# A change to a kernel

A Trainium2 kernel in raw Bass. Each change is traced through the code before it is run; then its result is given, and at the end why.

## The inputs

From the reference program:

~~~python
kernel_name = 'mk_decoder_preln_d2_seqx_r8_d50dd4'
~~~

The reference program's inputs, by name, type and shape:

~~~text
x: float32 [1, 1024, 128]
ctx_768: float32 [1, 6404, 96]
L0_attn_Wq: float32 [16, 128, 64]
L0_attn_Wk: float32 [16, 128, 64]
L0_attn_Wv: float32 [16, 128, 64]
L0_attn_Wp: float32 [1024, 128]
L0_attn_bp: float32 [128]
L0_xattn_Wq: float32 [128, 1024]
L0_xattn_Wk: float32 [96, 1024]
L0_xattn_Wv: float32 [96, 1024]
L0_xattn_Wo: float32 [1024, 128]
L0_xattn_bo: float32 [128]
L0_ffn_gate_w: float32 [128, 8]
L0_ffn_gate_b: float32 [8]
L0_ffn_sh_w1: float32 [128, 512]
L0_ffn_sh_b1: float32 [512]
L0_ffn_sh_w2: float32 [512, 128]
L0_ffn_sh_b2: float32 [128]
L0_ffn_ew1: float32 [8, 128, 512]
L0_ffn_eb1: float32 [8, 512]
L0_ffn_ew2: float32 [8, 512, 128]
L0_ffn_eb2: float32 [8, 128]
L1_attn_Wq: float32 [128, 128]
L1_attn_Wkv: float32 [128, 128]
L1_attn_Wout: float32 [128, 128]
L1_attn_bout: float32 [128]
L1_xattn_Wq: float32 [128, 512]
L1_xattn_Wk: float32 [96, 512]
L1_xattn_Wv: float32 [96, 512]
L1_xattn_Wo: float32 [512, 128]
L1_xattn_bo: float32 [128]
L1_ffn_Wg: float32 [128, 8]
L1_ffn_gamma: float32 [8, 128]
L1_ffn_beta: float32 [8, 128]
L1_ffn_W1: float32 [8, 128, 512]
L1_ffn_b1: float32 [8, 512]
L1_ffn_W2: float32 [8, 512, 128]
L1_ffn_b2: float32 [8, 128]
~~~

## The kernel

This version passes the check below. Parts that the changes do not touch are left out, as marked.

~~~python
from contextlib import ExitStack
import numpy as np
import concourse.bass as bass
from concourse import mybir
F32 = mybir.dt.float32
F32R = mybir.dt.float32r
ALU = mybir.AluOpType
ACT = mybir.ActivationFunctionType
AX = mybir.AxisListType
P = 128
N = 1024
D = 128
NT = N // P
# ... lines 14 to 16 left out
class Schedule:
    def __init__(self, keys, packed):
# ... lines 19 to 22 left out
        self.wide = wide = keys > N
        self.bufs = 6 if wide else 8
        self.groups = -(-self.tiles // 2)
        final = self.groups - 1
        self.alt = self.chunks - 4 if wide else 0
# ... lines 28 to 32 left out
        if wide:
            self.side[1][0, 0] = ("Q", 1)
            for c in self.order:
                first = min(g for (g, _), unit in zip(self.places[1], self.maxima[1]) if unit[2] == c)
                if first:
                    self.side[1][first - 1, 0] = ("K", c)
                else:
                    self.side[0][final - 1, 0] = ("K", c)
            for half, jobs in enumerate(([("V", c) for c in range(self.chunks)] + [("Q", 0)], [])):
                g = 2
                for job in [("D", 1 - half), ("YA", 1 - half), ("YB", 1 - half)] + jobs:
# ... lines 44 to 47 left out
        elif packed:
            for half in range(2):
                self.side[half] = {(2, 0): ("D", 1 - half), (2, 1): ("YA", 1 - half), (3, 0): ("YB", 1 - half),
                                   (3, 1): ("M", 1 - half)}
        else:
            self.side[0] = {(0, 0): ("Q", 0), (0, 1): ("K", 0), (1, 0): ("K", 1), (1, 1): ("D", 1), (2, 0): ("YA", 1),
                            (2, 1): ("YB", 1), (3, 0): ("Q", 1), (3, 1): ("M", 1)}
            self.side[1] = {(0, 0): ("V", 0), (1, 0): ("V", 1), (1, 1): ("D", 0), (2, 0): ("YA", 0), (2, 1): ("YB", 0),
# ... lines 56 to 82 left out
    def of_next(self, job):
        return job[0] in ("Q", "K", "V") or job == ("M", 0)
    def job(self, p, job, end=False):
        return len(self.lead) + p * len(self.jobs) + (self.jobs_at_end if end else self.jobs).index(job)
# ... lines 87 to 98 left out
class Pair:
    def __init__(self, p, par, hp):
        self.p, self.par, self.hp = p, par, hp
        self.first = isinstance(p, int) and p == 0
    def next(self):
        return Pair(self.p + 1, 1 - self.par, self.hp + self.par)
    def back(self):
        return Pair(self.p - 1, 1 - self.par, self.hp - (1 - self.par))
def pair_at(p):
    return Pair(p, p % 2, p // 2)
def over_pairs(eng, pairs, period):
    period(pair_at(0), False)
# ... lines 111 to 113 left out
    period(pair_at(pairs - 1), True)
def attention(nc, held, name, pairs, keys, X, ident, w, bias, xt, src=None, C=P, src_in=None, packed=None,
              scale=0.125):
    plan = Schedule(keys, packed is not None)
    TILES, CHUNKS, STEPS, ALT = plan.tiles, plan.chunks, plan.steps, plan.alt
    BUFS, GROUPS = plan.bufs, plan.groups
    ALT_KEYS = TILES * P - ALT * CHUNK
    ALT_END = keys - ALT * CHUNK
    with ExitStack() as ctx:
        def sb(n, shape, dt=F32):
            return ctx.enter_context(nc.sbuf_tensor(f"{name}_{n}", shape, dt))
        def sem(n):
            return held.enter_context(nc.semaphore(f"{name}_{n}"))
        if packed is None:
            if ALT:
                KHM, KLM = sb("KHM", [P, ALT * CHUNK], F32R), sb("KLM", [P, ALT * CHUNK], F32R)
            KHA = [sb(f"KHA{i}", [P, ALT_KEYS], F32R) for i in range(2)]
# ... lines 131 to 137 stand in the diff
            QS = [sb(f"QS{i}", [P, N], F32R) for i in range(2)]
        V = [sb(f"V{i}", [P, TILES, P]) for i in range(2)]
        PR = [sb(f"PR{i}", [P, 2, HALF]) for i in range(BUFS)]
        SH = [sb(f"SH{i}", [P, HALF], F32R) for i in range(2)]
        ONE = sb("ONE", [P, P], F32R)
        NM = sb("NM", [P, 4, 2, 64])
        MX = sb("MX", [P, 4, 2, plan.columns])
        OT = sb("OT", [P, HALF])
        RDEN = sb("RDEN", [P, 8])
        WO = sb("WO", [P, D])
        ones = sb("ones", [P, 2])
        BIAS = sb("BIAS", [P, D])
        def psum(n, banks):
            return ctx.enter_context(nc.psum_tensor(f"{name}_{n}", [P, 512 * banks], F32))
        S = [psum(f"S{i}", 2) for i in range(2)]
        XB = psum("XB", 2)
        O = psum("O", 1)
        SIDE = psum("SIDE", 1)
        filled, bias_in, bias_added = sem("filled"), sem("bias_in"), sem("bias_added")
        wq_in, wk_in, wv_in, wo_in = [sem(n) for n in ("wq_in", "wk_in", "wv_in", "wo_in")]
        kq_in = [sem(f"kq_in{i}") for i in range(2)]
        side_done, side_act, side_free = sem("side_done"), sem("side_act"), sem("side_free")
        x_done, x_free, shift_ready = sem("x_done"), sem("x_free"), sem("shift_ready")
        s_done, p_done, pv_done, evac = sem("s_done"), sem("p_done"), sem("pv_done"), sem("evac")
        summed, v_copied, v_made, v_taken = [sem(n) for n in ("summed", "v_copied", "v_made", "v_taken")]
        ROWS = [slice(0, 64), slice(64, 128)]
        LAST = pair_at(pairs - 1)
        FILLS = 5 + (4 if packed is None and TILES * P > keys else 0 if packed is None else 12)
        def high_parts(pair, job, end):
            if pair is None:
                return QK_LEAD.index(job) + 1
            return len(QK_LEAD) + pair.p * len(QK_JOBS) + (QK_END if end else QK_JOBS).index(job) + 1
        def number(pair, job, end):
            return plan.lead.index(job) if pair is None else plan.job(pair.p, job, end)
        def of_pair(pair, job):
            if pair is None:
                return pair_at(0)
            if plan.of_next(job):
# ... lines 176 to 182 stand in the diff
        def maxima_at(half, group, place, end):
            if end and half == 1:
                return []
            return [i for i, at in enumerate(plan.places[half]) if at == (group, place)]
        def steps_of(group):
            return range(2 * group, min(2 * group + 2, TILES))
        LEAD = [("side", ("Q", 0)), ("side", ("K", 0)), ("side", ("Q", 1)), ("V", 0)] if packed is None else []
        for c in range(CHUNKS):
            mine = [("max", i) for i, unit in enumerate(plan.maxima[0]) if unit[2] == c]
            LEAD += mine[:2]
# ... lines 193 to 198 stand in the diff
        plan.lead = [job for kind, job in LEAD if kind == "side"]
# ... lines 200 to 205 stand in the diff
            return KHM, KLM, c * CHUNK
        def q_at(par, half):
            return QH[2 * par + half], QL[2 * par + half]
        def lead_bank(i):
            return (XB, *S)[i % 3]
        with nc.Block() as block:
            @block.sync
            def _(sp):
                sp.dma_start(BIAS[:], bias.partition_broadcast(P)).then_inc(bias_in, 16)
                def load_q(p):
# ... lines 216 to 223 stand in the diff
                    for h in range(2):
                        rows = slice(64 * h, 64 * h + 24)
                        sp.dma_start(KS[pair.par][rows, :].bitcast(F32), packed["k"][2 * pair.p + h, :, :])\
                          .then_inc(kq_in[pair.par], 16)
                        sp.dma_start(QS[pair.par][rows, :].bitcast(F32), packed["q"][2 * pair.p + h, :, :])\
                          .then_inc(kq_in[pair.par], 16)
# ... lines 230 to 236 stand in the diff
                load_o(0)
                def period(pair, two_more):
                    if packed is not None:
                        if not pair.first:
                            sp.wait_ge(s_done, plan.step(pair.p, 0, 0))
                        load_packed(pair.next())
                    elif pair.first:
                        sp.wait_ge(side_done, plan.lead.index(("Q", 1)) + 1)
# ... lines 245 to 252 stand in the diff
                    if not pair.first:
                        sp.wait_ge(side_done, plan.job(pair.p, ("YB", 1)) + 1)
                        load_o(pair.p)
                    if packed is None and two_more:
                        if not plan.wide:
# ... lines 258 to 264 stand in the diff
                            sp.wait_ge(side_done, plan.job(pair.p, ("K", plan.order[-1])) + 1)
                            load_k(pair.p + 2)
                period(pair_at(0), True)
                if pairs > 4:
                    with sp.Fori(0, (pairs - 4) // 2) as it:
                        period(Pair(1 + 2 * it, 1, it), True)
                        period(Pair(2 + 2 * it, 0, it + 1), True)
                period(pair_at(pairs - 3), True)
                period(pair_at(pairs - 2), False)
                sp.wait_ge(side_done, plan.job(pairs - 1, ("YB", 1), True) + 1)
                load_o(pairs - 1)
            @block.gpsimd
            def _(pool):
# ... lines 278 to 293 left out
                if packed is not None:
                    for i in range(2):
                        fill(KS[i][:].bitcast(F32), 0.0)
                        fill(QS[i][:].bitcast(F32), 0.0)
                        fill(V[i][:], 0.0)
                        fill(V[i][:, :, 32:33], 1.0)
                        fill(V[i][:, :, 96:97], 1.0)
# ... lines 301 to 303 left out
                def add(pair, half, t):
# ... lines 305 to 310 left out
                    if t == 1:
                        if not pair.first:
                            if half == 0:
                                pool.wait_ge(side_done, plan.job(pair.p - 1, ("D", 0)) + 1)
                            else:
                                pool.wait_ge(side_done, plan.job(pair.p, ("D", 1)) + 1)
# ... lines 317 to 321 left out
                def copy_v(pair):
                    for h in range(2):
                        pool.tensor_copy(V[pair.par][:, :, 64 * h:64 * h + 8],
                                         packed["v"][:, :, bass.ds(16 * pair.p + 8 * h, 8)]).then_inc(v_copied, 1)
                if packed is not None:
                    copy_v(pair_at(0))
                def period(pair, end):
                    if packed is not None:
                        if not end:
                            if not pair.first:
                                pool.wait_ge(pv_done, plan.step(pair.p, 0, 0))
                            copy_v(pair.next())
                        return
                    for half in range(2):
                        for t in range(TILES):
                            add(pair, half, t)
                over_pairs(pool, pairs, period)
# ... lines 339 to 345 stand in the diff
                    act.wait_ge(side_done, n + 1)
                    if job[0] == "Q":
                        qh, _ = q_at(to.par, job[1])
                        act.activation(qh[:], SIDE[:], ACT.Copy, scale=scale).then_inc(side_act, 1)
                    elif job[0] == "K":
                        c, m = job[1], plan.chunk_keys(job[1])
                        kh, _, at = k_at(to.par, c)
                        if pair is not None and c < ALT:
                            act.wait_ge(s_done, plan.step(pair.p, 1, 4 * c + 3) + 1)
                        act.activation(kh[:, at:at + m], SIDE[:, 0:m], ACT.Copy).then_inc(side_act, 1)
                    else:
                        if not pair.first:
                            act.wait_ge(pv_done, plan.step(pair.p, 0, 0))
                        take_v(job[1], to, SIDE).then_inc(side_free, 1)
                def take_v(c, to, bank):
                    m = plan.chunk_keys(c)
                    whole, rest = divmod(m, P)
                    t0 = c * CHUNK // P
                    copy = act.activation(V[to.par][:, t0:t0 + whole, :],
                                          bank[:, 0:whole * P].rearrange("p (t e) -> p t e", e=P), ACT.Copy)
                    if rest:
                        copy = act.activation(V[to.par][0:rest, t0 + whole, :], bank[0:rest, whole * P:(whole + 1) * P],
                                              ACT.Copy)
                    return copy
                def take_output(pair, half, end):
                    act.wait_ge(pv_done, plan.step(pair.p, half, TILES - 1) + 1)
                    if half == 0:
                        act.wait_ge(side_done, plan.job(pair.p, ("YB", 1), end) + 1)
                    else:
                        act.wait_ge(side_done, plan.job(pair.p, ("YB", 0), end) + 1)
                    act.activation(OT[:], O[:], ACT.Copy).then_inc(evac, 1)
                def probabilities(pair, half, t):
                    u = half * TILES + t
                    g = plan.step(pair.p, half, t)
                    kp = plan.tile_keys(t)
                    act.wait_ge(s_done, g + 1)
                    if not (pair.first and u < BUFS):
                        act.wait_ge(pv_done, g - BUFS + 1)
                        if packed is None:
                            owner, was = (pair, u - BUFS) if u >= BUFS else (pair.back(), u - BUFS + STEPS)
                            n = plan.added(owner.p, *divmod(was, TILES))
                            act.wait_ge(summed, n)
                    act.activation(PR[u % BUFS][0:kp, :, :].rearrange("p h q -> p (h q)"), S[u % 2][0:kp, :], ACT.Exp)\
                       .then_inc(p_done, 1)
# ... lines 390 to 398 stand in the diff
                            for t in steps_of(group):
                                probabilities(pair, half, t)
                            for job in side_jobs(half, group, 0, end) + side_jobs(half, group, 1, end):
                                side(pair, job, end)
                            if group == 0:
                                if half:
                                    take_output(pair, 0, end)
                                elif not pair.first:
                                    take_output(pair.back(), 1, False)
                over_pairs(act, pairs, period)
                take_output(LAST, 1, True)
            @block.vector
            def _(dve):
                dve.wait_ge(bias_in, 16)
                dve.tensor_tensor(X[:], X[:], BIAS[:].unsqueeze(1).broadcast_to([P, NT, D]), ALU.add)\
                   .then_inc(bias_added, 1)
                def output(half, ps, h, n):
                    dve.wait_ge(side_free, n)
                    last = None
                    for t in range(4):
                        xt = X[:, 4 * half + t, :]
                        last = dve.scalar_tensor_tensor(xt, ps[:, t * D:(t + 1) * D], RDEN[:, 2 * t + h:2 * t + h + 1],
                                                        xt, ALU.mult, ALU.add)
                    last.then_inc(side_free, 1)
                def side(pair, job, end):
# ... lines 424 to 430 stand in the diff
                        dve.wait_ge(side_free, n)
                        dve.engine_nop().then_inc(side_free, 1)
                        return
                    dve.wait_ge(side_done, n + 1)
                    if kind == "Q":
                        qh, ql = q_at(to.par, job[1])
                        dve.wait_ge(side_act, high_parts(pair, job, end))
                        dve.scalar_tensor_tensor(ql[:], SIDE[:], scale, qh[:].bitcast(F32), ALU.mult, ALU.subtract)\
                           .then_inc(side_free, 1)
                    elif kind == "K":
                        m = plan.chunk_keys(job[1])
                        kh, kl, at = k_at(to.par, job[1])
# ... lines 443 to 445 left out
                    elif kind == "M":
                        dve.tensor_copy(SH[job[1]][:], SIDE[:]).then_inc(side_free, 1)
                    elif kind == "D":
                        dve.reciprocal(RDEN[:], SIDE[:, 0:8]).then_inc(side_free, 1)
                    else:
                        if pair.first:
                            dve.wait_ge(bias_added, 1)
                        output(job[1], SIDE, "YA YB".split().index(kind), n)
                def maximum(n, bank, unit):
                    q, tiles, _, column, _, m = unit
                    dve.wait_ge(x_done, n + 1)
                    dve.tensor_reduce(MX[:, q:q + tiles, :, column], bank[:].rearrange("p (h k) -> p h k", h=2)
# ... lines 458 to 463 left out
                for kind, job in LEAD:
                    if kind == "max":
                        maximum(job, lead_bank(job), plan.maxima[0][job])
                    elif kind == "side":
# ... lines 468 to 493 left out
            def _(pe):
# ... lines 495 to 499 left out
                            last = pe.matmul(SIDE[:, 2 * t:2 * t + 2], OT[:, q], ones[:], start=True, stop=True)
                            continue
                        for h in range(2):
                            last = pe.matmul(SIDE[:, 2 * t + h:2 * t + h + 1], SUM[half][:, h, q], ones[:, 0:1],
                                             start=True, stop=True)
                    return last
                def outputs(h):
                    last = None
                    for t in range(4):
                        last = pe.matmul(SIDE[:, t * D:(t + 1) * D], OT[ROWS[h], t * P:(t + 1) * P], WO[ROWS[h], :],
                                         start=True, stop=True)
                    return last
                def values(c, to, bank):
                    m = plan.chunk_keys(c)
                    last = None
                    pe.wait_ge(wv_in, 16 * (to.p + 1))
# ... lines 516 to 522 stand in the diff
                    kind = job[0]
                    n = number(pair, job, end)
                    to = of_pair(pair, job)
                    last = None
                    if pair is not None or n:
                        pe.wait_ge(side_free, n)
                    if absent(pair, job):
                        last = pe.matmul(SIDE[0:1, 0:1], ident[:, 0:1], ident[:, 0:1], start=True, stop=True)
                    elif kind == "Q":
                        pe.wait_ge(wq_in, 16 * (to.p + 1))
                        last = pe.matmul(SIDE[:], WQ[:], xt[:, job[1] * HALF:(job[1] + 1) * HALF], start=True, stop=True)
                    elif kind == "K":
                        c, m = job[1], plan.chunk_keys(job[1])
                        pe.wait_ge(wk_in, 16 * (to.p + 1))
                        last = pe.matmul(SIDE[:, 0:m], WK[0:C, :], src[0:C, c * CHUNK:c * CHUNK + m], start=True, stop=True)
                    elif kind == "V":
                        last = values(job[1], to, SIDE)
                    elif kind == "M":
                        pe.wait_ge(shift_ready, 1 if pair is None else 2 * to.p + job[1] + 1)
# ... lines 542 to 544 left out
                    elif kind == "D":
                        if packed is None:
                            pe.wait_ge(summed, plan.added(to.p, job[1], TILES - 1))
                        else:
                            pe.wait_ge(evac, 2 * to.p + job[1] + 1)
                        last = denominators(job[1])
                    else:
                        pe.wait_ge(evac, 2 * to.p + job[1] + 1)
                        pe.wait_ge(wo_in, 16 * (to.p + 1))
                        last = outputs("YA YB".split().index(kind))
                    last.then_inc(side_done, 1)
                def maximum(pair, half, bank, unit):
                    q, tiles, c, _, first, m = unit
                    last = None
                    for t in range(tiles):
                        for h in range(2):
                            out = bank[:, h * 512 + t * m:h * 512 + (t + 1) * m]
                            if packed is None:
                                qh, _ = q_at(pair.par, half)
                                kh, _, at = k_at(pair.par, c)
                                last = pe.matmul(out, qh[ROWS[h], (q + t) * P:(q + t + 1) * P],
                                                 kh[ROWS[h], at + first:at + first + m], start=True, stop=True)
                            else:
                                at = half * HALF + (q + t) * P
                                k = c * CHUNK + first
# ... lines 570 to 572 left out
                def next_maximum(pair, half, end, i):
                    unit = plan.maxima[half][i]
                    pe.wait_ge(x_free, plan.maximum(pair.p, half, i))
                    if half == 1 and packed is not None:
                        to = pair.next()
                        pe.wait_ge(kq_in[to.par], 64 * (to.hp + 1))
                    elif half == 1:
                        pe.wait_ge(side_free, plan.job(pair.p, ("K", unit[2])) + 1)
                    maximum(pair.next() if half else pair, 1 - half, XB, unit)
                def scores(pair, half, t, end):
                    u = half * TILES + t
                    g = plan.step(pair.p, half, t)
                    if t == 0:
                        if half:
                            pe.wait_ge(side_free, plan.job(pair.p, ("M", 1), end) + 1)
                        elif pair.first:
# ... lines 589 to 591 left out
                    if not (pair.first and u < 2):
# ... lines 593 to 601 left out
                    last = None
                    for i, (stat, mov) in enumerate(terms):
                        for h in range(2):
                            last = pe.matmul(S[u % 2][:, h * 512:(h + 1) * 512], stat[ROWS[h], :], mov[ROWS[h], :],
                                             start=i == 0, stop=i == len(terms) - 1)
                    last.then_inc(s_done, 1)
                def product(pair, half, t):
                    u = half * TILES + t
                    kp = plan.tile_keys(t)
                    if t == 0:
                        if half or not pair.first:
                            pe.wait_ge(evac, 2 * pair.p + half)
# ... lines 614 to 620 stand in the diff
                        last = pe.matmul(O[ROWS[h], :], V[pair.par][0:kp, t, ROWS[h]], PR[u % BUFS][0:kp, h, :],
                                         start=t == 0, stop=t == TILES - 1)
                    last.then_inc(pv_done, 1)
                pe.wait_ge(filled, FILLS)
                if src_in is not None:
                    pe.wait_ge(*src_in)
                if packed is not None:
                    pe.wait_ge(kq_in[0], 64)
# ... lines 629 to 638 stand in the diff
                        unit = plan.maxima[0][job]
                        if packed is None:
                            pe.wait_ge(side_free, plan.lead.index(("K", unit[2])) + 1)
                        maximum(pair_at(0), 0, lead_bank(job), unit)
                def period(pair, end):
                    for half in range(2):
                        for group in range(GROUPS):
                            def maxima(place):
                                for i in maxima_at(half, group, place, end):
                                    next_maximum(pair, half, end, i)
                            def sides(place):
                                for job in side_jobs(half, group, place, end):
                                    side(pair, job, end)
                            due = [(pair, half, t) for t in steps_of(group - 1)] if group else\
                                [(pair, 0, t) for t in steps_of(GROUPS - 1)] if half else\
                                [] if pair.first else [(pair.back(), 1, t) for t in steps_of(GROUPS - 1)]
# ... lines 655 to 658 left out
                            if plan.wide and group == GROUPS - 1:
# ... lines 660 to 676 left out
                pe.wait_ge(wo_in, 16 * pairs)
# ... lines 678 to 686 left out
def layer_norm(nc, sems, name, eps, src, XH, XT, ident, load=None):
    with ExitStack() as ctx:
        def sb(n, shape, dt=F32):
            return ctx.enter_context(nc.sbuf_tensor(f"{name}_{n}", shape, dt))
# ... lines 691 to 698 left out
        with nc.Block() as block:
# ... lines 700 to 705 left out
            def _(dve):
                if load is not None:
                    dve.wait_ge(sems.loaded, 16 * len(load))
                for t in range(NT):
                    dve.bn_stats(STATS[:, t, :], src[:, t, :]).then_inc(sems.stats, 1)
# ... lines 711 to 717 left out
                for t in range(NT):
                    dve.tensor_scalar(XH[:, t, :], src[:, t, :], MV[:, t, 0:1], RSTD[:, t:t + 1],
# ... lines 720 to 737 left out
def small_attention(nc, held, name, ready, X, XT, ident, const, scale):
    QUADS, HEADS, DH = 4, 4, 8
    PERIODS, GROUPS = 2 * QUADS, NT
    SHIFT_ROW, AHEAD = 3 * DH, 4
# ... lines 742 to 744 left out
    with ExitStack() as ctx:
        def sb(n, shape, dt=F32):
            return ctx.enter_context(nc.sbuf_tensor(f"{name}_{n}", shape, dt))
        def sem(n):
            return held.enter_context(nc.semaphore(f"{name}_{n}"))
# ... lines 750 to 753 left out
        Q, K = sb("Q", [P, N]), sb("K", [P, N])
# ... lines 755 to 757 left out
        V = sb("V", [P, NT, 16, 32])
# ... lines 759 to 765 left out
        O, SIDE = psum("O", 1), psum("SIDE", 1)
        filled, projected, turned, split, v_turned, v_copied, pick_in, picked, packed = [
            sem(n) for n in ("filled", "projected", "turned", "split", "v_turned", "v_copied", "pick_in", "picked", "packed")]
        lead_done, lead_free, x_done, x_free, shift_ready = [
            sem(n) for n in ("lead_done", "lead_free", "x_done", "x_free", "shift_ready")]
        side_done, side_free, evac, inverted = [sem(n) for n in ("side_done", "side_free", "evac", "inverted")]
        s_done, p_done, pv_done, bias_added = [sem(n) for n in ("s_done", "p_done", "pv_done", "bias_added")]
        QUARTER = [slice(32 * j, 32 * j + 32) for j in range(HEADS)]
# ... lines 774 to 776 left out
        for p in range(PERIODS):
# ... lines 778 to 783 left out
            elif p % 2 and p + 1 < PERIODS:
# ... lines 785 to 791 left out
        def units_of(p, g):
            first = (p * GROUPS + g + 1) * AHEAD
            return [k for k in range(first, first + AHEAD) if UNITS + k < PERIODS * UNITS]
        with nc.Block() as block:
            @block.gpsimd
            def _(pool):
                pool.memset(V[:], 1.0).then_inc(filled, 1)
                pool.memset(NM[:], 0.0).then_inc(filled, 1)
            @block.tensor
            def _(pe):
                def pick(terms, q, half, out):
                    rows = QUARTER[q]
                    for i, (which, parts) in enumerate(terms):
                        last = pe.matmul(out, PICK[rows, which * P:(which + 1) * P], parts[rows, halves(half)],
# ... lines 806 to 808 left out
                def scores(out, p, t, c, j):
                    q, half = divmod(p, 2)
                    rows = QUARTER[j]
                    at = half * HALF + t * P
                    return pe.matmul(out, QS[q % 2][rows, at:at + P], KS[q % 2][rows, c * CHUNK:(c + 1) * CHUNK],
                                     start=True, stop=True)
                def maximum(k):
# ... lines 816 to 818 left out
                    if (t, c, j) == (0, 0, 0):
                        if p % 2 == 0:
                            pe.wait_ge(side_free, number["Q0", p // 2] + 1)
                        elif p > 1:
                            pe.wait_ge(side_free, number["Q1", p // 2] + 1)
                    scores(XB[:, halves(k % 2)], p, t, c, j).then_inc(x_done, 1)
                def side(job):
# ... lines 826 to 835 left out
                    elif kind[0] == "K":
                        last = pick(KEYS, of, int(kind[1]), SIDE[:])
                    elif kind[0] == "Q":
                        last = pick(QUERIES, of, int(kind[1]), SIDE[:])
                    elif kind == "T":
# ... lines 841 to 843 left out
                    elif kind == "B":
                        for t in range(4):
                            last = pe.transpose(SIDE[:, t * P:(t + 1) * P], OQ[:, t * P:(t + 1) * P], ident[:])
                    else:
                        for t in range(4):
                            last = pe.matmul(SIDE[:, t * D:(t + 1) * D], OT[:, t * P:(t + 1) * P], WO[:, of // 2, :],
                                             start=True, stop=True)
                    last.then_inc(side_done, 1)
                def tiles(p, t):
# ... lines 853 to 856 left out
                    for pair in range(2):
                        if g:
                            pe.wait_ge(p_done, 2 * (g - 1) + pair + 1)
                        for h in range(2):
                            rows = QUARTER[2 * pair + h]
                            last = pe.matmul(S[pair][:, halves(h)], KS[q % 2][rows, t * P:(t + 1) * P],
                                             QS[q % 2][rows, halves(half)], start=True, stop=True)
                        last.then_inc(s_done, 1)
                def products(g):
# ... lines 866 to 869 left out
                    for j in range(HEADS):
                        last = pe.matmul(O[QUARTER[j], :], V[:, t, HEADS * (p // 2) + j, :], PR[g % 3][:, j, :],
# ... lines 872 to 874 left out
                for w, at in ((2, (XB, XB)), (3, (O, SIDE)), (0, (S[0], S[0])), (1, (S[1], S[1]))):
# ... lines 876 to 878 left out
                for half in range(2):
                    pe.wait_ge(turned, 3 * half + 3)
                    for t in range(4):
                        k = half * HALF + t * P
                        last = pe.transpose(XB[:, k:k + P], K[:, k:k + P], ident[:])
                    last.then_inc(v_turned, 1)
                pe.wait_ge(pick_in, 1)
                for half in range(2):
                    pe.wait_ge(split, 1 + half)
                    pe.wait_ge(turned, 7 if half == 0 else 11)
                    pick(KEYS, 0, half, (O, SIDE)[half][:]).then_inc(picked, 1)
# ... lines 890 to 923 left out
            def _(dve):
# ... lines 925 to 943 left out
                turn(K, 0, 0, XB[:, halves(0)], O[:])
                turn(K, 0, 1, XB[:, halves(1)], SIDE[:])
                low(KL, K, KH, 0, 1.0, 1)
                turn(Q, 1, 0, S[0][:, halves(0)], S[1][:, halves(0)])
                low(KL, K, KH, 1, 1.0, 2)
                turn(Q, 1, 1, S[0][:, halves(1)], S[1][:, halves(1)])
                low(QL, Q, QH, 0, scale, 3)
                low(QL, Q, QH, 1, scale, 4)
                dve.tensor_tensor(X[:], X[:], BIAS[:].unsqueeze(1).broadcast_to([P, NT, D]), ALU.add).then_inc(bias_added, 1)
# ... lines 953 to 969 left out
                def side(job):
# ... lines 971 to 977 left out
                    elif kind == "T":
# ... lines 979 to 984 left out
                    elif kind == "Y":
# ... lines 986 to 1010 left out
            def _(act):
# ... lines 1012 to 1015 left out
                def values(half):
                    act.wait_ge(v_turned, half + 1)
                    act.wait_ge(filled, 1)
                    act.activation(V[:, 4 * half:4 * half + 4, :, 0:DH].rearrange("p t h e -> p (t h) e"),
                                   XB[:, halves(half)].rearrange("p (h e) -> p h e", e=DH), ACT.Copy).then_inc(v_copied, 1)
                def keys(q, half, bank):
                    return act.activation(KS[q % 2][:, halves(half)], bank, ACT.Identity, bias=PICK_IN[:, 4 * P:])
                def queries(q, half, bank):
                    return act.activation(QS[q % 2][:, halves(half)], bank, ACT.Copy)
                act.wait_ge(*ready)
                act.activation(PICK[:], PICK_IN[:, 0:4 * P], ACT.Copy).then_inc(pick_in, 1)
                high(KH, K, 0, 1.0, 3)
                high(KH, K, 1, 1.0, 6)
                values(0)
                values(1)
                act.wait_ge(picked, 1)
                keys(0, 0, O[:]).then_inc(packed, 1)
                high(QH, Q, 0, scale, 10)
                act.wait_ge(picked, 2)
                keys(0, 1, SIDE[:]).then_inc(packed, 1)
                high(QH, Q, 1, scale, 14)
# ... lines 1037 to 1039 left out
                def side(job):
# ... lines 1041 to 1043 left out
                    if kind[0] == "K":
                        keys(of, int(kind[1]), SIDE[:]).then_inc(side_free, 1)
                    elif kind[0] == "Q":
                        queries(of, int(kind[1]), SIDE[:]).then_inc(side_free, 1)
                    elif kind == "B":
                        act.activation(OT[:], SIDE[:], ACT.Copy).then_inc(side_free, 1)
                def take_output(p):
# ... lines 1051 to 1053 left out
                    act.activation(OT[:], O[:], ACT.Copy).then_inc(evac, 1)
# ... lines 1055 to 1069 left out
def experts(nc, held, name, count, gated, X, XH, XT, ident, dram, func, normed, prefetch=None):
# ... lines 1071 to 1073 left out
    with ExitStack() as ctx:
        def sb(n, shape, dt=F32):
            return ctx.enter_context(nc.sbuf_tensor(f"{name}_{n}", shape, dt))
        def sem(n):
            return held.enter_context(nc.semaphore(f"{name}_{n}"))
# ... lines 1079 to 1081 left out
        B2 = sb("B2", [16, D])
        W1 = [sb(f"W1{i}", [P, F]) for i in range(2)]
        W2 = [sb(f"W2{i}", [P, KF, D]) for i in range(2)]
# ... lines 1085 to 1089 left out
        ACC = sb("ACC", [P, NT, D])
# ... lines 1091 to 1094 left out
        C = {n: sb(n, [P, NT]) for n in ("m", "neg", "den", "rden", "v1", "v2", "pos", "sum", "e", "w1", "w2")}
        UP = [ctx.enter_context(nc.psum_tensor(f"{name}_UP{i}", [P, 512], F32)) for i in range(4)]
        DN = [ctx.enter_context(nc.psum_tensor(f"{name}_DN{i}", [P, 512], F32)) for i in range(4)]
        const_in, logits, r, exp_done, turned, wt, b2_done, acc0 = [
            sem(n) for n in ("const_in", "logits", "r", "exp_done", "turned", "wt", "b2_done", "acc0")]
        w1_in = [sem(f"w1_in{i}") for i in range(2)]
        w2_in = [sem(f"w2_in{i}") for i in range(2)]
        up_done, h_done, dn_done, acc_done, xe_done, x_done = [
            sem(n) for n in ("up_done", "h_done", "dn_done", "acc_done", "xe_done", "x_done")]
# ... lines 1104 to 1111 left out
        with nc.Block() as block:
# ... lines 1113 to 1138 left out
            def _(pe):
# ... lines 1140 to 1155 left out
                def down(e, par, ep):
                    pe.wait_ge(h_done, 8 * e + 8)
                    pe.wait_ge(w2_in[par], 16 * (ep + 1))
                    for g in range(2):
                        if not isinstance(e, int) or e >= 2:
                            pe.wait_ge(acc_done, 2 * e + g - 3 + 4)
                        for j in range(4):
                            t = 4 * g + j
                            for k in range(KF):
                                last = pe.matmul(DN[2 * par + g][:, j * D:(j + 1) * D], H[par][:, k, t * P:(t + 1) * P],
# ... lines 1166 to 1174 left out
                for t in range(NT):
                    last = pe.matmul(DN[t // 4][:, t % 4 * D:(t % 4 + 1) * D], WT[0:count, t * P:(t + 1) * P],
# ... lines 1177 to 1186 left out
            def _(act):
# ... lines 1188 to 1190 left out
                else:
                    act.wait_ge(r, 12)
                    act.activation(C["e"][:], C["neg"][:], ACT.Exp).then_inc(exp_done, 1)
# ... lines 1194 to 1206 left out
            def _(dve):
# ... lines 1208 to 1225 left out
                def wide(c):
                    return c[:].unsqueeze(2).broadcast_to([P, NT, G])
                def pick(src, one, value):
                    then(dve.tensor_reduce(value[:], src[:], AX.X, ALU.max))
                    then(dve.tensor_tensor(R["eq"][:], src[:], wide(value), ALU.is_equal))
                    then(dve.tensor_tensor(R["eq"][:], R["eq"][:], REV[:], ALU.mult))
                    then(dve.tensor_reduce(C["pos"][:], R["eq"][:], AX.X, ALU.max))
                    then(dve.tensor_tensor(one[:], R["eq"][:], wide(C["pos"]), ALU.is_equal))
# ... lines 1234 to 1236 left out
                if normed is None:
                    then(dve.tensor_tensor(R["score"][:], lg, GB[:].unsqueeze(1).broadcast_to([P, NT, G]), ALU.add))
                    then(dve.tensor_reduce(C["m"][:], R["score"][:], AX.X, ALU.max))
                    then(dve.tensor_tensor(R["tmp"][:], R["score"][:], wide(C["m"]), ALU.subtract))
                    dve.wait_ge(exp_done, 1)
                    then(dve.tensor_reduce(C["den"][:], R["prob"][:], AX.X, ALU.add))
                    then(dve.reciprocal(C["rden"][:], C["den"][:]))
                    then(dve.tensor_tensor(R["score"][:], R["prob"][:], wide(C["rden"]), ALU.mult))
                    pick(R["score"], R["one1"], C["v1"])
                    then(dve.scalar_tensor_tensor(R["rest"][:], R["one1"][:], -2.0, R["score"][:], ALU.mult, ALU.add))
                    pick(R["rest"], R["one2"], C["v2"])
                    then(dve.tensor_tensor(C["sum"][:], C["v1"][:], C["v2"][:], ALU.add))
                    then(dve.tensor_scalar(C["sum"][:], C["sum"][:], 1e-9, None, ALU.add))
                    then(dve.reciprocal(C["rden"][:], C["sum"][:]))
                    then(dve.tensor_tensor(C["w1"][:], C["v1"][:], C["rden"][:], ALU.mult))
                    then(dve.tensor_tensor(C["w2"][:], C["v2"][:], C["rden"][:], ALU.mult))
                else:
                    then(dve.tensor_copy(R["score"][:], lg))
                    pick(R["score"], R["one1"], C["v1"])
                    then(dve.scalar_tensor_tensor(R["rest"][:], R["one1"][:], -3e38, R["score"][:], ALU.mult, ALU.add))
                    then(dve.tensor_reduce(C["v2"][:], R["rest"][:], AX.X, ALU.max))
                    then(dve.tensor_tensor(R["eq"][:], R["rest"][:], wide(C["v2"]), ALU.is_equal))
                    then(dve.tensor_tensor(R["eq"][:], R["eq"][:], REV[:], ALU.mult))
                    then(dve.tensor_tensor(C["neg"][:], C["v2"][:], C["v1"][:], ALU.subtract))
                    assert steps == 12
                    then(dve.tensor_reduce(C["pos"][:], R["eq"][:], AX.X, ALU.max))
                    then(dve.tensor_tensor(R["one2"][:], R["eq"][:], wide(C["pos"]), ALU.is_equal))
                    dve.wait_ge(exp_done, 1)
                    then(dve.tensor_scalar(C["den"][:], C["e"][:], 1.0, None, ALU.add))
                    then(dve.reciprocal(C["w1"][:], C["den"][:]))
                    then(dve.tensor_tensor(C["w2"][:], C["e"][:], C["w1"][:], ALU.mult))
                    then(dve.tensor_tensor(C["sum"][:], C["w1"][:], C["w2"][:], ALU.add))
                then(dve.tensor_tensor(R["one1"][:], R["one1"][:], wide(C["w1"]), ALU.mult))
                then(dve.tensor_tensor(R["one2"][:], R["one2"][:], wide(C["w2"]), ALU.mult))
# ... lines 1271 to 1274 left out
                for g in range(2):
                    dve.tensor_copy(ACC[:, 4 * g:4 * g + 4, :],
                                    DN[g][:].rearrange("p (t d) -> p t d", d=D)).then_inc(acc_done, 1)
# ... lines 1278 to 1280 left out
                else:
                    for t in range(NT):
                        last = dve.scalar_tensor_tensor(ACC[:, t, :], XH[:, t, :], C["sum"][:, t:t + 1], ACC[:, t, :],
# ... lines 1284 to 1289 left out
                def add(e, par, ep):
# ... lines 1291 to 1294 left out
                    for g in range(2):
                        dve.wait_ge(dn_done, 2 * e + g + 1)
                        for j in range(4):
                            t = 4 * g + j
                            last = dve.scalar_tensor_tensor(ACC[:, t, :], DN[2 * par + g][:, j * D:(j + 1) * D],
# ... lines 1300 to 1327 left out
def build(nc, a, out, stages=None):
    with ExitStack() as held, ExitStack() as ctx:
        norms = NormSemaphores(nc, held)
        def sb(n, shape, dt=F32):
            return ctx.enter_context(nc.sbuf_tensor(n, shape, dt))
        X = sb("X", [P, NT, D])
        XT = sb("XT", [P, N])
        ident = sb("ident", [P, P])
        def norm_only(name, **kw):
            with nc.sbuf_tensor(f"{name}_XH", [P, NT, D], F32) as XH:
# ... lines 1338 to 1341 left out
        on = (lambda s: stages is None or s in stages)
        ctx_in = load_context(nc, held, a["ctx"], CTX)
        norm_only("ln0", load=[(X[:], x_dram), (ident[:], a["ident"])])
        if on("a0"):
            attention(nc, held, "a0", 8, N, X, ident, [a[f"L0_attn_{n}"] for n in ("Wq", "Wk", "Wv", "Wp")],
                      a["L0_attn_bp"], XT, src=XT)
        if on("c0"):
            norm_only("ln1")
            attention(nc, held, "c0", 8, KEYS, X, ident, [a[f"L0_xattn_{n}"] for n in ("Wq", "Wk", "Wv", "Wo")],
                      a["L0_xattn_bo"], XT, src=CTX, C=a["ctx"].shape[0], src_in=ctx_in)
        const_in = held.enter_context(nc.semaphore("rotary_in"))
        with ExitStack() as middle:
            def part(n, shape, dt=F32):
                return middle.enter_context(nc.sbuf_tensor(n, shape, dt))
            const = dict(W=part("W", [P, 4, P]), cos=part("COS", [P, N]), sin=part("SIN", [P, N]),
                         pick=part("PICK", [P, 4 * P + 1]), wo=part("WO", [P, 4, D]), bias=part("BIAS", [P, D]))
            if on("f0"):
# ... lines 1359 to 1366 left out
                with nc.sbuf_tensor("XH", [P, NT, D], F32) as XH:
# ... lines 1368 to 1374 left out
        if on("c1"):
            norm_only("ln4")
            attention(nc, held, "c1", 4, KEYS, X, ident, [a[f"L1_xattn_{n}"] for n in ("Wq", "Wk", "Wv", "Wo")],
                      a["L1_xattn_bo"], XT, src=CTX, C=a["ctx"].shape[0], src_in=ctx_in)
        if on("f1"):
            XH = sb("XH_last", [P, NT, D])
            layer_norm(nc, norms, "ln5", 1e-5, X, XH, XT, ident)
            XH2, XT2 = sb("XH2", [P, NT, D]), sb("XT2", [P, N])
# ... lines 1383 to 1387 left out
def lay_out(x):
# ... lines 1389 to 1403 left out
    o["L0_attn_Wp"] = stacked(x["L0_attn_Wp"].reshape(E, 16, D).transpose(1, 0, 2))
    for n, h in (("L0", 16), ("L1", 8)):
        for m in ("Wq", "Wk", "Wv"):
            o[f"{n}_xattn_{m}"] = side_by_side(split(x[f"{n}_xattn_{m}"], h))
        o[f"{n}_xattn_Wo"] = stacked(x[f"{n}_xattn_Wo"].reshape(h, E, D))
# ... lines 1409 to 1413 left out
    def by_row_tiles(w):
        return w.reshape(w.shape[0], -1, P, D).transpose(0, 2, 1, 3)
# ... lines 1416 to 1422 left out
    o["L1_attn_Wout"] = np.zeros((4, 32, 4, D), f)
    o["L1_attn_Wout"][:, 0:8] = x["L1_attn_Wout"].reshape(4, 4, 8, D).transpose(1, 2, 0, 3)
    o["L1_attn_Wout"] = o["L1_attn_Wout"].reshape(P, 4, D)
# ... lines 1426 to 1444 left out
def kernel(**inputs):
# ... lines 1446 to 1451 left out
    out = nc.dram_tensor("out", (1, N, D), F32, kind="ExternalOutput").ap()
# ... lines 1453 to 1455 left out
~~~

## The check

Each version is built for the chip and then run in the instruction-level simulator with its race detector on. The run must end, and the outputs must be finite and agree with the reference within bounds. A version can fail by a data race, a semaphore race, a deadlock, NaN or inf, wrong values, a read of memory that it has not written, or a refusal by the build. The simulator fills memory that was never written with NaN and refuses most reads of bytes that still belong to an earlier tile.

## Change 1, to the kernel above

~~~diff
--- before.py
+++ after.py
@@ -131,7 +131,8 @@
             KLA = [sb(f"KLA{i}", [P, ALT_KEYS], F32R) for i in range(2)]
             QH = [sb(f"QH{i}", [P, HALF], F32R) for i in range(4)]
             QL = [sb(f"QL{i}", [P, HALF], F32R) for i in range(4)]
-            WQ, WK, WV = sb("WQ", [P, P]), sb("WK", [P, P]), sb("WV", [P, P])
+            WQ, WK = sb("WQ", [P, P]), sb("WK", [P, P])
+            WV = [sb(f"WV{i}", [P, P]) for i in range(2)]
             SUM = [sb(f"SUM{i}", [P, 2, HALF]) for i in range(2)]
         else:
             KS = [sb(f"KS{i}", [P, N], F32R) for i in range(2)]
@@ -176,7 +177,9 @@
                 return pair.next()
             return pair.back() if job[0] in ("D", "YA", "YB") and job[1] == 1 else pair
         def absent(pair, job):
-            return pair is not None and pair.first and job[0] in ("D", "YA", "YB") and job[1] == 1
+            if pair is None or not pair.first:
+                return False
+            return job[0] in ("D", "YA", "YB") and job[1] == 1 or plan.wide and job[0] == "V"
         def side_jobs(half, group, place, end):
             job = plan.side[half].get((group, place))
             return [] if job is None or (end and plan.of_next(job)) else [job]
@@ -193,6 +196,8 @@
             if packed is None and c + 1 < CHUNKS:
                 LEAD += [("side", ("K", c + 1))]
             LEAD += mine[2:]
+            if plan.wide:
+                LEAD += [("V2", c)]
             if packed is None and c + 1 < CHUNKS:
                 LEAD += [("V", c + 1)]
         LEAD += [("side", ("M", 0))]
@@ -200,6 +205,8 @@
         QK_LEAD = [j for j in plan.lead if j[0] in "QK"]
         QK_JOBS = [j for j in plan.jobs if j[0] in "QK"]
         QK_END = [j for j in plan.jobs_at_end if j[0] in "QK"]
+        def lead_values(kind, c):
+            return [entry for entry in LEAD if entry[0] in ("V", "V2")].index((kind, c))
         def k_at(par, c):
             if c >= ALT:
                 return KHA[par], KLA[par], (c - ALT) * CHUNK
@@ -216,8 +223,8 @@
                     sp.dma_start(WQ[:], w[0][p, :, :]).then_inc(wq_in, 16)
                 def load_k(p):
                     sp.dma_start(WK[0:C, :], w[1][p, :, :]).then_inc(wk_in, 16)
-                def load_v(p):
-                    sp.dma_start(WV[0:C, :], w[2][p, :, :]).then_inc(wv_in, 16)
+                def load_v(p, par):
+                    sp.dma_start(WV[par][0:C, :], w[2][p, :, :]).then_inc(wv_in, 16)
                 def load_o(p):
                     sp.dma_start(WO[:], w[3][p, :, :]).then_inc(wo_in, 16)
                 def load_packed(pair):
@@ -230,7 +237,9 @@
                 if packed is None:
                     load_q(0)
                     load_k(0)
-                    load_v(0)
+                    load_v(0, 0)
+                    if plan.wide:
+                        load_v(1, 1)
                 else:
                     sp.wait_ge(filled, FILLS)
                     load_packed(pair_at(0))
@@ -245,8 +254,9 @@
                         load_q(1)
                         sp.wait_ge(side_done, plan.lead.index(("K", CHUNKS - 1)) + 1)
                         load_k(1)
-                        sp.wait_ge(v_made, CHUNKS)
-                        load_v(1)
+                        if not plan.wide:
+                            sp.wait_ge(v_made, CHUNKS)
+                            load_v(1, 1)
                     if packed is None and not plan.wide and two_more:
                         sp.wait_ge(side_done, plan.job(pair.p, ("K", CHUNKS - 1)) + 1)
                         load_k(pair.p + 2)
@@ -258,7 +268,7 @@
                             sp.wait_ge(side_done, plan.job(pair.p, ("Q", 1)) + 1)
                             load_q(pair.p + 2)
                         sp.wait_ge(side_done, plan.job(pair.p, ("V", CHUNKS - 1)) + 1)
-                        load_v(pair.p + 2)
+                        load_v(pair.p + 2, pair.par)
                         if plan.wide:
                             sp.wait_ge(side_done, plan.job(pair.p, ("Q", 1)) + 1)
                             load_q(pair.p + 2)
@@ -339,7 +349,7 @@
             @block.scalar
             def _(act):
                 def side(pair, job, end):
-                    if job[0] not in ("Q", "K", "V"):
+                    if job[0] not in ("Q", "K", "V") or absent(pair, job):
                         return
                     n = number(pair, job, end)
                     to = of_pair(pair, job)
@@ -390,9 +400,9 @@
                 for kind, job in LEAD:
                     if kind == "side":
                         side(None, job, False)
-                    elif kind == "V":
-                        act.wait_ge(v_made, job + 1)
-                        take_v(job, pair_at(0), O).then_inc(v_taken, 1)
+                    elif kind in ("V", "V2"):
+                        act.wait_ge(v_made, lead_values(kind, job) + 1)
+                        take_v(job, pair_at(int(kind == "V2")), O).then_inc(v_taken, 1)
                 def period(pair, end):
                     for half in range(2):
                         for group in range(GROUPS):
@@ -424,7 +434,7 @@
                     kind = job[0]
                     n = number(pair, job, end)
                     to = of_pair(pair, job)
-                    if kind == "V":
+                    if kind == "V" and not absent(pair, job):
                         return
                     if absent(pair, job):
                         dve.wait_ge(side_done, n + 1)
@@ -516,7 +526,7 @@
                     for j in range(-(-m // P)):
                         rows = min(P, m - j * P)
                         k = c * CHUNK + j * P
-                        last = pe.matmul(bank[0:rows, j * P:(j + 1) * P], src[0:C, k:k + rows], WV[0:C, :],
+                        last = pe.matmul(bank[0:rows, j * P:(j + 1) * P], src[0:C, k:k + rows], WV[to.par][0:C, :],
                                          start=True, stop=True)
                     return last
                 def side(pair, job, end):
@@ -614,7 +624,7 @@
                         if packed is not None and half == 0:
                             pe.wait_ge(v_copied, 2 * (pair.p + 1))
                         if packed is None and half == 0 and pair.first:
-                            pe.wait_ge(v_taken, CHUNKS)
+                            pe.wait_ge(v_taken, (1 + plan.wide) * CHUNKS)
                     pe.wait_ge(p_done, plan.step(pair.p, half, t) + 1)
                     last = None
                     for h in range(2):
@@ -629,10 +639,11 @@
                 for kind, job in LEAD:
                     if kind == "side":
                         side(None, job, False)
-                    elif kind == "V":
-                        if job:
-                            pe.wait_ge(v_taken, job)
-                        values(job, pair_at(0), O).then_inc(v_made, 1)
+                    elif kind in ("V", "V2"):
+                        n = lead_values(kind, job)
+                        if n:
+                            pe.wait_ge(v_taken, n)
+                        values(job, pair_at(int(kind == "V2")), O).then_inc(v_made, 1)
                     else:
                         if job >= 3:
                             pe.wait_ge(x_free, job - 2)
~~~

### Trace

1. The hunks, in order.
- `WV` becomes two SBUF tensors `WV0`, `WV1` of `[P, P]`.
- `absent` also covers every "V" job of the first pair when `plan.wide`.
- `LEAD` gains `("V2", c)` when wide.
- `lead_values` numbers the V and V2 entries.
- `load_v(p, par)` writes `WV[par]`. The start of SP issues `load_v(0, 0)` and, when wide, `load_v(1, 1)`. The wait on `v_made` before load 1 remains only in the narrow schedule. The later load uses `pair.par`.
- ACT skips absent jobs and takes V2 into `V[1]`. DVE answers absent V jobs.
- PE reads `WV[to.par]`, waits for `(1 + plan.wide) * CHUNKS` on `v_taken`, and makes both V and V2 in bank `O`.

2. Is there space? One more `[128, 128]` fp32 tensor costs 512 bytes per partition. The total cannot be formed from the printed lines, and the growth is small. The operands of the matmul keep their dtype and shape. Nothing here points to a refusal.

3. Which parity does each load use? Pair p has par p % 2. `load_v(pair.p + 2, pair.par)` at p = 0 writes `WV[0]` for pair 2; at p = 1 it writes `WV[1]` for pair 3; at p = 5 of 8 pairs, `WV[1]` for pair 7. The reader is `WV[to.par]`, with `to` the next pair for a V job. Pair 1's V jobs make pair 2's values from `WV[0]`. The indices agree, in the `Fori` as well, since its pairs carry constant parities 1 and 0.

4. Does a load overwrite a buffer still being read? Narrow: `load_v(1, 1)` follows `v_made >= CHUNKS` and writes an unused buffer. Wide: load 2 into `WV[0]` waits for `side_done` at pair 0's last V job. That job is absent, a dummy matmul, but PE issues it after all lead matmuls, and the Trainium skill's TensorE page states that matmuls complete in program order. Load 3 into `WV[1]` waits for pair 1's last V job, later still. This is closed.

5. Does the absent V job keep `side_done` and `side_free` in step? PE waits `side_free >= n`, writes `SIDE[0:1, 0:1]` and increments `side_done`. ACT returns before its wait and adds nothing. DVE no longer returns for it, waits `side_done >= n + 1`, then `dve.wait_ge(side_free, n)`, and its `engine_nop` adds one. Each absent job gives exactly one increment per semaphore. A V job of pair 1 gets its single increment from ACT's `take_v`, while DVE returns. For `pair is None` the new `absent` gives False, so lead jobs are unaffected.

6. Does the lead rotation through `O` hold? The filtered order is V0, V2 0, V1, V2 1, and so on, with n = 0, 1, 2, 3. For n = 1 PE waits `v_taken >= 1`, which ACT raises after reading `O` for V0; ACT's wait is `v_made >= 2`. The last entry has n = 2·CHUNKS − 1. Then `product` of pair 0 waits `v_taken >= 2 * CHUNKS` before writing `O`. With wide False, no V2 exists and the bound is CHUNKS. No wait cycle appears in this rotation, as on `v_taken` each V2 waits only for the entry before it. DVE's handling of unknown LEAD kinds lies partly in left-out lines; the printed branches match "max" and "side" only.

7. Who orders the writes of `V[1]`? The Pool fills precede PE's `filled` wait, which precedes `v_made` and so ACT's copy. The first reader is pair 1's `product`, on PE after its wait for `2 * CHUNKS`. ACT next writes `V[1]` in pair 2's V jobs, after `pv_done >= plan.step(pair.p, 0, 0)`, which covers pair 1's reads. Ordered.

8. Is each wait on `wv_in` tied to its own load? PE runs `pe.wait_ge(wv_in, 16 * (to.p + 1))`. For V0, to.p = 0 and the threshold is 16. For V2, to.p = 1 and the threshold is 32. Before the change the second load was issued after `sp.wait_ge(v_made, CHUNKS)`. PE had then passed the wait at 16, so only load 0 could supply the first 16 increments.

9. In the wide schedule SP now issues `load_v(0, 0)` and `load_v(1, 1)` back to back, both `.then_inc(wv_in, 16)`, with nothing waited for between them. Does queue order save the first wait? The Trainium skill's DMA page says that a DMA's 16 increments come separately from the engines that carry it, that completion is not FIFO per issuing engine, and that two DMAs in flight on one semaphore can let a threshold pass before the earlier one has landed. For example, 10 increments from load 0 and 6 from load 1 give 16 while part of `WV[0]` has not landed. The wait for 16 can thus be met by different increments.

10. Could another wait shield PE first? The preceding lead jobs wait on `wq_in` and `wk_in`, which are other loads and prove nothing about `WV[0]`. `filled` and `src_in` do not involve `wv_in` either. The 32 threshold for V2 is sound, being the total of both loads, and load 2 comes only after a PE job following that wait. The fault is therefore confined to the threshold of 16.

11. Is the path used? `plan.wide` is `keys > N`; `c0` and `c1` pass `KEYS`, whose value is not printed. The wide branches, with `ALT`, exist for keys above 1024, and `a0` at N keys is narrow. So c0 is expected to be wide and to meet the fault in its lead.

12. Weighing: buffers, counts and bank `O` hold. The two outstanding loads sharing `wv_in`, with a wait at the intermediate value 16, are a semaphore race by construction, whatever the simulated timing. A matching data race on `WV[0]` is its consequence, and the semaphore report is expected first. The forecast is failure with a semaphore race.

Verdict before the run: it fails with a semaphore race (chance of passing: 6 in 100).

### Result

The version failed with a semaphore race.

~~~text
SemaphoreRace: PE (I-10246) waits for semaphore $136 c0_wv_in >= 16, which can be met by SP (I-3354) (incremented it to 16) and also by SP (I-3355) (incremented it to 32): on hardware the wait may pass after either.
~~~

## Trying a fix

Step 9 found this: SP I-3354 and I-3355 are `load_v(0, 0)` and `load_v(1, 1)`, and PE I-10246 waits for `c0_wv_in >= 16` before `V` 0. Load 1 must start after load 0 has landed; one SP wait supplies that order.

~~~diff
--- before.py
+++ after.py
@@ -240,4 +240,5 @@
                     load_v(0, 0)
                     if plan.wide:
+                        sp.wait_ge(wv_in, 16)
                         load_v(1, 1)
                 else:
~~~

With load 1 behind the wait, only load 0 can supply the first 16; load 2 follows `V2`, which waits for 32, and each later load follows a job that waited for all earlier ones. No count or space changes, and load 0 waits for nothing on PE, so no cycle arises. The risk left is a hidden fault in the wide lead or in DVE's answers to absent `V` jobs, whose callers are partly unprinted. Chance of passing: 87 in 100.

The patched version passed the check.

The pass confirms that the added wait closes the race; the patched version was not run on a chip. It cures the fault with more order than the data need: "Load 1 must start after load 0 has landed" is too strong, since a semaphore for each `WV` buffer would also separate the counts. The overlap of the two first loads is given up, and `load_o(0)` now also waits behind load 0.

## Why change 1 failed

The deciding rule comes from the message and from the Trainium skill's DMA page: increments arrive engine by engine, so with two DMAs in flight on one semaphore a threshold can pass before the earlier one has landed. Before the change, load 1 stood behind `sp.wait_ge(v_made, CHUNKS)`, and PE raises `v_made` only after its wait for load 0. In the wide schedule the change drops that wait, so a chip could multiply by a partly loaded `WV[0]`; not run.

The trace in hindsight. The forecast was right. Step 9 decided it, with step 8 supplying the threshold of 16 and the lost wait on `v_made`. The result settles the doubt of step 11: `c0` does take the wide path. The other accesses in steps 4 to 7 gain support from the patched version, which leaves their lines unchanged and only delays load 1 and what SP issues after it. Step 6 rested partly on left-out DVE lines, and step 11 on the unprinted value of `KEYS`. The data race on `WV[0]` named in step 12 was not reported separately, and the patched version passed without one.

To carry over. When a single load buffer becomes two and the second load is issued early, check whether both DMAs still increment one semaphore on which a wait uses an intermediate value, and which removed wait used to keep them apart.
